# A change to a kernel

A Trainium2 kernel in raw Bass. Each change is traced through the code before it is run; then its result is given, and at the end why.

## The inputs

From the reference program:

~~~python
kernel_name = 'mk_recurrent_d4_jaxref_r8_c0a422'
~~~

The reference program's inputs, by name, type and shape:

~~~text
L0_attn_hidden_states: float32 [2, 1024, 128]
L0_attn_w_q: float32 [32, 128]
L0_attn_w_k: float32 [32, 128]
L0_attn_w_v: float32 [32, 128]
L0_attn_w_o: float32 [128, 32]
L0_attn_gate: float32 [1]
L0_attn_memory: float32 [32, 32]
L0_attn_memory_norm: float32 [32]
L0_ffn_cond: float32 [4, 512, 64]
L0_ffn_mask: float32 [4, 512]
L0_ffn_W_shared: float32 [128, 128]
L0_ffn_W_expert: float32 [128, 128]
L0_ffn_W_gate: float32 [128, 7]
L0_ffn_bias: float32 [128]
L1_attn_W_in: float32 [128, 512]
L1_attn_b_in: float32 [512]
L1_attn_W_xp: float32 [256, 64]
L1_attn_b_xp: float32 [64]
L1_attn_W_dt: float32 [256, 128]
L1_attn_b_dt: float32 [128]
L1_attn_W_out: float32 [256, 128]
L1_attn_b_out: float32 [128]
L1_attn_A_log: float32 [64]
L1_attn_D: float32 [128]
L1_ffn_norm_weight: float32 [128]
L1_ffn_router_w: float32 [8, 128]
L1_ffn_sw1: float32 [128, 512]
L1_ffn_sb1: float32 [512]
L1_ffn_sw2: float32 [512, 128]
L1_ffn_sb2: float32 [128]
L1_ffn_ew1: float32 [8, 128, 512]
L1_ffn_eb1: float32 [8, 512]
L1_ffn_ew2: float32 [8, 512, 128]
L1_ffn_eb2: float32 [8, 128]
L2_attn_w_G: float32 [8, 4, 128]
L2_attn_b_G: float32 [8, 4]
L2_attn_w_K: float32 [8, 64, 128]
L2_attn_w_V: float32 [8, 64, 128]
L2_attn_w_Q: float32 [8, 64, 128]
L2_attn_w_O: float32 [512, 128]
L2_attn_init_K_rec: float32 [4, 32, 64]
L2_attn_init_V_rec: float32 [4, 32, 64]
L2_ffn_W_r: float32 [128, 128]
L2_ffn_W_k: float32 [128, 128]
L2_ffn_W_v: float32 [128, 128]
L2_ffn_mu_r: float32 [128]
L2_ffn_mu_k: float32 [128]
L3_attn_w_qkv: float32 [192, 128]
L3_attn_w_out: float32 [128, 64]
L3_attn_b_out: float32 [128]
L3_ffn_router_w: float32 [16, 128]
L3_ffn_router_bias: float32 [16]
L3_ffn_up_proj: float32 [16, 128, 64]
L3_ffn_gate_proj: float32 [16, 128, 64]
L3_ffn_down_proj: float32 [16, 64, 128]
L3_ffn_sh_gate: float32 [128, 128]
L3_ffn_sh_up: float32 [128, 128]
L3_ffn_sh_down: float32 [128, 128]
~~~

## The kernel

This version passes the check below. Parts that the changes do not touch are left out, as marked.

~~~python
from contextlib import ExitStack
import numpy as np
import concourse.bass as bass
from concourse import mybir
ALU = mybir.AluOpType
ACT = mybir.ActivationFunctionType
AX = mybir.AxisListType
F32 = mybir.dt.float32
BF16 = mybir.dt.bfloat16
U32 = mybir.dt.uint32
B, T, D = 2, 1024, 128
P = 128
GT = 512
G = T // GT
CT = 128
C = GT // CT
# ... lines 17 to 24 left out
SB = 4
# ... lines 26 to 30 left out
def due(name, s):
    return [i for i, slot in enumerate(SLOT[name]) if slot == s]
def group(k):
    return k // NBLK * NSB + k % NBLK // SB
HJ = H1 // P
NH, NE, L, DK = 8, 4, 32, 64
NB = T // L
GB = GT // L
MB = GB // 2
E3, H3 = 16, 64
EP3 = E3 // 2
NEG = -1e30
def blocks_in(k):
# ... lines 44 to 49 stand in the diff
    "queries": [-2, 1, 1, -1, 10, 10, 10, 10],
    "gate_r": [1, 20],
    "gate_k": [4, 15],
# ... lines 53 to 65 left out
    "grown": [-1, -1, 0, 1, 6, 8, 10, 10],
    "base": [-1, 0, 4, 3, 9, 10, 11, 15],
    "weigh_v": [-1, -1, 2, 2, 7, 9, 12, 12],
    "weigh_p": [-1, -1, 5, 8, 9, 11, 14, 13],
# ... lines 70 to 76 stand in the diff
    "route_in3": [19],
    "keys_in3": [19],
    "values_in3": [20],
# ... lines 80 to 96 left out
BESIDE = {0: ("M0.0", "F1"), 1: ("M0.1", "F1"), 2: ("F1",), 3: ("F1",), 4: ("F1",), 5: ("F1",), 6: ("F1",), 7: ("F1",),
          8: ("F1",), 9: ("F1",), 10: ("F1",), 11: ("F1",), 12: ("F1",),
          23: ("M1.0",), 24: ("M1.0", "G0"), 25: ("S1.0", "G0"), 26: ("M1.0", "G0"), 27: ("S1.0", "G0"), 28: ("M1.1",),
# ... lines 100 to 111 stand in the diff
         ("gate", 1)]
SMALL0 = [("mem", DM + 1), ("wo", D)]
PACK1 = [("win", 512), ("wdt", 2 * D), ("wxp", 2 * ST), ("wout", 2 * D), ("rw", E1), ("sw1", H1), ("sw2", HJ * D)]
BIAS1 = [("bin", 4), ("bdt", 1), ("bout", 1), ("dskip", 1), ("wn", 1), ("sb1", HJ), ("sb2", 1), ("eb1", E1 * HJ)]
SMALL1 = [("alog", 1), ("bxp", 1)]
PACK2 = [("wg", 32), ("wkv", NH * 128), ("wq", NH * DK), ("wo", 4 * D), ("init", NE * L),
# ... lines 118 to 124 stand in the diff
def constants():
    k = np.arange(P)
    eye = np.eye(P, dtype=np.float32)
    c = dict(ident=eye, center=eye - np.float32(1 / D), mean=np.full((P, P), 1 / D, np.float32),
# ... lines 129 to 134 left out
    b = dict(ident=eye, above=np.where(k[None] > k[:, None], np.float32(NEG), np.float32(0)))
    return (np.concatenate([c[n].astype(np.float32) for n, _ in CONST], 1),
            np.concatenate([b[n].astype(mybir.dt.np(BF16)) for n, _ in CONSTB], 1))
def columns(pack):
    at, out = 0, {}
# ... lines 140 to 143 left out
class Steps:
    def __init__(self, sem, batch, reached):
        self.sem, self.batch, self.count, self.reached = sem, batch, 0, reached
    def step(self, *milestone, by=1):
        self.count += by
        if milestone:
            self.reached[(self.batch,) + milestone] = (self.sem.name, self.count)
        return self.sem, by
class Names:
    def __init__(self, table, now):
        self.table, self.now = table, now
# ... lines 155 to 158 left out
def four_layers(nc, known, x_in, cf, cb, p0, s0, p1, b1, s1, eb2, ew1, ew2, p2, bg, p3, wout3, out):
    everything = {}
    with ExitStack() as ctx:
        def sb(name, shape, dt=F32):
            return ctx.enter_context(nc.sbuf_tensor(name, shape, dt))
        sems = {}
        def sem(name):
            sems[name] = ctx.enter_context(nc.semaphore(name))
            return sems[name]
        def at_of(b, *milestone):
            name, value = known[(b,) + milestone] if known else ("stores", 16)
            return sems[name], value
        def packed(tile, pack):
            where, _ = columns(pack)
# ... lines 173 to 177 left out
        w1s = sb("w1s", [ST, 2])
        w_eb2 = sb("w_eb2", [P, D])[ST:ST + E1]
        w_ew2 = sb("w_ew2", [P, E1 * H1])
        kvs = w_ew2[:].rearrange("p (k b a d) -> p k b a d", k=4, a=2, d=P)
        v3 = w_ew2[:, 0:2 * C * DK].rearrange("p (c k) -> p c k", k=DK)
        arow = sb("arow", [2 * C * NE, 4, L + 1])
        work = sb("work", [P, GB * 2 * P])
        abc = work[:, 0:3 * NE * 4 * (L + 1)].rearrange("p (r m) -> p r m", r=3)
        ring1 = work[:, 0:2 * T].rearrange("p (r h) -> p r h", r=4)
        fetched = work[:, 2 * T:].rearrange("p (c k d) -> p c k d", k=2, d=P)
        slots_in = [nc.dram_tensor(f"slots_in_{n}", (NB3 * P, D), F32).ap() for n in range(B)]
        slots_out = [nc.dram_tensor(f"slots_out_{n}", (NBLK * P, D), F32).ap() for n in range(B)]
        slots_out3 = [nc.dram_tensor(f"slots_out3_{n}", (NB3 * P, D), F32).ap() for n in range(B)]
# ... lines 191 to 197 stand in the diff
        dest3 = sb("dest3", [P, B, 2, 2 * C], U32)
        block_e3 = sb("block_e3", [P, B, NB3], U32)
        w3t = sb("w3", [P, columns(HERE3)[1]])
        w_out3 = sb("w_out3", [DK, D])
        W0, S0, S1 = packed(w0t, PACK0), packed(w0s, SMALL0), packed(w1s, SMALL1)
        W1 = packed(w1t, PACK1) | packed(w1b, BIAS1)
        W2, W3 = packed(w2t, PACK2), packed(w3t, HERE3)
        const = sb("const", [P, columns(CONST)[1]])
        constb = sb("constb", [P, columns(CONSTB)[1]], BF16)
        K, KB = packed(const, CONST), packed(constb, CONSTB)
        ident = K["ident"]
# ... lines 209 to 234 left out
        def take(shape, parts=P, dt=F32):
            n = int(np.prod(shape))
            words = n if dt == F32 or dt == U32 else (n + 1) // 2
            v = room[0:parts, used[0]:used[0] + words]
            used[0] += words
            ends.append(used[0])
            if dt != F32:
                v = v.bitcast(dt)
            names = "abcdef"[:len(shape)]
            if len(shape) == 1:
                return v
            return v.rearrange(f"p ({' '.join(names)}) -> p {' '.join(names)}", **dict(zip(names, shape)))
# ... lines 247 to 323 left out
        grown = take([2, NE, 4, L + 1])
        base = take([2, NE, 4, L + 1])
# ... lines 326 to 335 left out
        of = xk
# ... lines 337 to 369 left out
        o3 = take([2, GT], DK)
        assert used[0] <= spare_b, (used[0], spare_b)
# ... lines 372 to 380 stand in the diff
        shared3 = [w1t[:, 0:T].rearrange("p (g t) -> p g t", g=G), shared_t]
        mixed3 = [w1t[:, T:2 * T].rearrange("p (g t) -> p g t", g=G), s1out]
        assert max(ends) <= ROOM, ends
        banks = ctx.enter_context(nc.psum_tensor("bank", [P, 8, GT], F32))
        bank = [banks[:, i] for i in range(8)]
        ready = {n: sem(f"loaded_{n}") for n in ("input", "second", "first", "one", "experts", "blank", "two", "three", "down")}
        stores, scattered = sem("stores"), [sem(f"scattered_{n}") for n in range(B)]
        rows_out_sem = [sem(f"rows_out_{i}") for i in range(2)]
        fetched_sem = [sem(f"fetched_{g}") for g in range(G)]
        decays_out = [sem(f"decays_out_{n}") for n in range(B)]
# ... lines 391 to 396 stand in the diff
        rows_in_sem = [sem(f"rows_in_{i}") for i in range(2)]
        once = Steps(sem("once"), 0, everything)
        once_v, once_a = Steps(sem("once_vector"), 0, everything), Steps(sem("once_scalar"), 0, everything)
        prog = {(e, l, b): Steps(sem(f"l{l}_b{b}_{e}"), b, everything) for b in range(B) for l in range(4)
                for e in ("tensor", "vector", "scalar", "gpsimd")}
        prog |= {(e, 4, 0): Steps(sem(f"blocks_{e}"), 0, everything) for e in ("tensor", "vector", "scalar")}
        def gs(g):
            return slice(g * GT, (g + 1) * GT)
        def cs(c):
            return slice(c * CT, (c + 1) * CT)
        def streams(makers, now):
            live = {}
            def advance(name):
                kept = list(now)
                now[:] = [2 if name[0] == "N" else 3 if name[0] in "ERAUBZ" else 1, int(name[1])]
                if name not in live:
                    live[name] = makers[name[0]](*[int(n) for n in name[3:]])
                next(live[name], None)
                now[:] = kept
            return advance
        with nc.Block() as block:
# ... lines 418 to 429 left out
            def _(sp):
                xv = x_in.rearrange("b p t -> (b p) t")
                ov = out.rearrange("b p t -> (b p) t")
                for name, pieces in (
                        ("input", ((const[:], cf), (xs[:, 0], xv[0:P]))),
                        ("second", ((xs[:, 1], xv[P:2 * P]),)),
# ... lines 436 to 439 left out
                    for dst, src in pieces:
                        sp.dma_start(dst, src).then_inc(ready[name], 16)
                sp.wait_ge(*at_of(0, "blank"))
                for n in range(B):
                    sp.dma_start(slots_in[n].rearrange("(b p) d -> p b d", p=P),
                                 work[:].rearrange("p (b d) -> p b d", d=P)).then_inc(ready["blank"], 16)
                for name, pieces in (("two", ((w2t[:], p2), (constb[:], cb))),):
                    for dst, src in pieces:
# ... lines 448 to 459 stand in the diff
                        sp.wait_ge(scattered[n], 16 * 4 * C)
                    if q >= 2:
                        sp.wait_ge(*at_of(0, "tr1", q - 2))
                    lo = q % NSB * SB * P
                    sp.dma_start(rows_in[:, q % 2, 0:len(ks)], slots_in[n][lo:lo + len(ks) * P].rearrange(
                        "(b p) d -> p b d", p=P)).then_inc(rows_in_sem[q % 2], 16)
                sp.wait_ge(ready["blank"], 16 * B)
                for k in range(B * NBLK):
                    n = k // NBLK
                    if k % NBLK == 0:
                        sp.wait_ge(*at_of(n, "block_e"))
                    if k >= 4:
                        sp.wait_ge(*at_of(0, "hb", k - 4, 1))
                    e = nc.values_load(block_e[0:1, n, k % NBLK:k % NBLK + 1], engines=[mybir.EngineType.SP], min_val=0,
                                       max_val=(E1 - 1) * H1)
                    sp.dma_start(ring1[:, k % 4], ew1.rearrange("p e h -> p (e h)")[:, bass.ds(e, H1)]).then_inc(
# ... lines 476 to 482 left out
                def store(n, g):
                    sp.wait_ge(*at_of(n, "x out", g))
                    sp.dma_start(ov[n * P:(n + 1) * P, gs(g)], xs[:, n, gs(g)]).then_inc(stores, 16)
                def put_decays(n):
                    sp.wait_ge(*at_of(n, "arow"))
                    sp.dma_start(decays[n].rearrange("k (e m) -> (k e) m", e=NE),
                                 arow[:].rearrange("p b t -> p (b t)")).then_inc(decays_out[n], 16)
                    sp.wait_ge(decays_out[n], 16)
                def get_decays(n, k):
                    j = n * 2 * C + k
                    if j < 3:
                        sp.wait_ge(*at_of(0, "hb", B * NBLK - 1, 1))
                    else:
                        b, before = divmod(j - 3, 2 * C)
                        sp.wait_ge(*at_of(b, "grown", before))
                        sp.wait_ge(*at_of(b, "base", before))
                    sp.dma_start(abc[:, j % 3], decays[n][k:k + 1].to_broadcast([P, NE * 4 * (L + 1)])).then_inc(
                        decays_in[j % 3], 16)
                def load_rows3(n, q):
                    if q == 0:
                        sp.wait_ge(scattered3[n], 16 * 4 * C)
                    if n or q >= 2:
                        b, before = before3(n, q)
                        sp.wait_ge(*at_of(b, "tr3", before))
                    sp.dma_start(rows_in3[:, q % 2], slots_in[n][q * SB * P:(q + 1) * SB * P].rearrange(
                        "(b p) d -> p b d", p=P)).then_inc(rows_in3_sem[q % 2], 16)
                def store_rows3(n, q):
# ... lines 510 to 530 stand in the diff
                sp.wait_ge(stores, 16 * G * B)
            @block.tensor
            def _(pe):
# ... lines 534 to 536 left out
                def at(*m):
                    return at_of(now[1], *m)
                def step(*m):
                    growing.discard((now[1],) + m)
                    return prog["tensor", now[0], now[1]].step(*m)
                def fresh(ring, *job):
                    while True:
                        i = rings[ring][turn[ring] % len(rings[ring])]
                        turn[ring] += 1
                        if owner.get(i) not in growing:
                            break
                    emptied(i)
                    owner[i] = (now[1],) + job
                    if job[0] in ("ff", "s", "o3", "eo", "pv") or job[0:2] == ("xc", 1) or (ring, job[0]) == ("misc", "xc"):
                        growing.add(owner[i])
                    reached[job + ("bank",)] = i
                    return bank[i]
# ... lines 554 to 565 left out
                def mm(o, lhsT, rhs, start=True, stop=True):
                    return nc.tensor.matmul(o, lhsT, rhs, start=start, stop=stop, skip_group_check=True)
# ... lines 568 to 738 left out
                advance = streams(dict(F=front, S=shared, C=combined, M=mamba, T=tail, N=entry2, G=gathered,
                                       E=lambda: entry3(), R=lambda: rank3(), A=lambda g: attention3(g),
                                       U=lambda g: unit3(g), B=lambda: blocks3(), Z=lambda: tail3()), now)
                def expert_blocks():
# ... lines 743 to 758 left out
                    def second(k):
                        q, n = group(k), k % NBLK % SB
                        if n == 0:
                            eo[0] = fresh("slow", "eo", q)
                        if k == 0:
                            pe.wait_ge(ready["experts"], 16)
                        e = nc.values_load(block_e[0:1, k // NBLK, k % NBLK:k % NBLK + 1], engines=[mybir.EngineType.PE],
                                           min_val=0, max_val=(E1 - 1) * H1)
                        for half in range(2):
                            pe.wait_ge(*at("hidb", k, half))
                            for j in (2 * half, 2 * half + 1):
                                i = mm(eo[0][:, cs(n)], hidb[:, k % 3, j], w_ew2[:, bass.ds(e + j * P, P)],
                                       start=j == 0, stop=j == HJ - 1)
                        i.then_inc(*step("eo_k", k))
                        if k == blocks_of(q)[-1]:
                            reached[("eo", q)] = reached[("eo_k", k)]
                            growing.discard((now[1], "eo", q))
# ... lines 776 to 806 left out
                def layer2():
# ... lines 808 to 811 left out
                    def products(i):
                        o = fresh("misc", "kv2", i)
                        for b in range(2):
                            n = 2 * i + b
                            for j in range(4):
                                last = mm(o[L * j:L * (j + 1), b * 256:(b + 1) * 256], x2[:, n * L:(n + 1) * L],
# ... lines 818 to 872 left out
                    def project(g, half):
# ... lines 874 to 876 left out
                        for j in range(2):
                            pe.wait_ge(*at("yt", 4 * g + 2 * half + j))
                        for j in range(4):
                            i = mm(pv_bank[1][:, t], W2["wo"][:, cs(j)], yt[:, j, t], start=j == 0, stop=j == 3)
                        i.then_inc(*(step("s", 2, g) if half else step()))
                    for s in SLOTS:
# ... lines 883 to 915 left out
                            values_of(i)
                        for i in due("value", s):
# ... lines 918 to 924 stand in the diff
                        i = mm(o[:, c * E3:(c + 1) * E3], xn[3][:, gs(g)][:, cs(c)], W3["rw"])
                    i.then_inc(*step("rt3", g))
                def keys_in3(g, ring):
                    mm(fresh(ring, "qk3", g)[:], W3["wqk"], xn[3][:, gs(g)]).then_inc(*step("qk3", g))
                def values_in3(g, ring):
                    o = fresh(ring, "v3", g)
                    for c in range(C):
                        i = mm(o[:, c * DK:(c + 1) * DK], xn[3][:, gs(g)][:, cs(c)], W3["wv"])
# ... lines 933 to 956 left out
                def attention3(g):
                    def score(c):
# ... lines 959 to 961 left out
                        for k in range(halves):
                            keys = min(GT, (n + 1) * CT - k * GT)
                            o = fresh("quick", "s3", n, k)
                            last = k == halves - 1
# ... lines 966 to 1001 left out
                    for c in range(C):
                        j = nc.tensor.transpose(o[0:DK, cs(c)], ot3[:, g % 2, c], ident[:])
# ... lines 1004 to 1006 left out
                    mm(fresh("slow", "s", 3, g)[:], w_out3[:], o3[:, g]).then_inc(*step("s", 3, g))
                def unit3(g):
                    xg = xn[3][:, gs(g)]
                    mm(fresh("quick", "gate3", g)[:], W3["shg"], xg).then_inc(*step("gate3", g))
                    mm(fresh("quick", "up3", g)[:], W3["shu"], xg).then_inc(*step("up3", g))
                    yield
                    pe.wait_ge(*at("hh3", g))
# ... lines 1014 to 1022 stand in the diff
                        for i in range(SB):
# ... lines 1024 to 1059 stand in the diff
                    for g in range(G):
                        pe.wait_ge(*at("acc3", g))
                        o = fresh("slow", "rt3b", g)
                        for c in range(C):
                            i = nc.tensor.transpose(o[:, cs(c)], acc3[now[1]][:, g * C + c], ident[:])
                        i.then_inc(*step("rt3b", g))
                        yield
                for n in range(B):
                    now[1] = n
                    pe.wait_ge(ready["second" if n else "input"], 16 if n else 32)
# ... lines 1070 to 1075 left out
                pe.wait_ge(ready["first"], 16 * 5)
# ... lines 1077 to 1082 left out
                pe.wait_ge(ready["one"], 32)
# ... lines 1084 to 1094 left out
            def _(act):
                now = [0, 0]
                reached = Names(everything, now)
                def at(*m):
                    return at_of(now[1], *m)
                def held(*job):
                    return known.get((now[1],) + job + ("bank",), 0)
                def psum(*job):
                    return bank[held(*job)]
                def step(*m):
                    return prog["scalar", now[0], now[1]].step(*m)
                def after(*needs):
                    s = s_now()
                    if not s.count and now[0]:
                        s = prog["scalar", now[0] - 1, now[1]]
                    if s.count:
                        act.wait_ge(s.sem, s.count)
                    for m in needs:
                        act.wait_ge(*at(*m))
                def fn(o, i, f, bias=0.0, scale=1.0, **kw):
                    return nc.scalar.activation(o, i, f, bias=bias, scale=scale, **kw)
                def square(l, g):
                    after(("xc", l, g))
                    if l:
                        before = BEFORE[l, now[1]]
# ... lines 1120 to 1183 left out
                def front():
# ... lines 1185 to 1203 left out
                    fn(pr[:], psum("rt1")[:, 0:2 * C * E1].rearrange("p (c k) -> p c k", k=E1), ACT.Exp,
                       scale=-1.0).then_inc(*step("rt1", "read"))
# ... lines 1206 to 1275 left out
                def tail():
# ... lines 1277 to 1284 left out
                    for g in range(G):
                        act.wait_ge(*at("u", g))
                        fn(acc[:, g * C:(g + 1) * C].rearrange("p c k -> p (c k)"), shared_t[:, g], ACT.Tanh,
                           scale=0.5).then_inc(*step("tz", 1, g))
# ... lines 1289 to 1306 left out
                advance = streams(dict(F=front, S=shared, C=combined, M=mamba, T=tail, N=entry2, G=gathered,
# ... lines 1308 to 1336 left out
                def gates():
# ... lines 1338 to 1345 left out
                    fn(arow[:, :, 1:L + 1], psum("g2")[0:2 * C * NE, 256:256 + P].rearrange("p (b t) -> p b t", t=L), ACT.Relu,
                       scale=-1.0, bias=1.0).then_inc(*step("arow"))
                def layer2():
                    def queries(i):
                        after(("q2", i), ("s2", MB - 1) if i >= 4 else ("chains",))
                        fn(qf[:, :, i % 4], psum("q2", i)[:].rearrange("p (l q) -> p l q", q=L), ACT.Copy,
                           scale=DK ** -0.5).then_inc(*step("qf", i))
# ... lines 1353 to 1457 left out
                def rank3():
                    n = now[1]
                    for g in range(G):
# ... lines 1461 to 1465 left out
                        fn(tok3[:, g * C:(g + 1) * C], psum("tok3", g)[:].rearrange("p (c k) -> p c k", k=P),
                           ACT.Copy).then_inc(*step("tok3", g, "read"))
                    yield
                def attention3(g):
# ... lines 1470 to 1484 left out
                    def turned(c):
                        n = g * C + c
                        halves = (n + 4) // 4
                        for k in range(halves):
                            kc = min(4, n + 1 - 4 * k)
                            after(("pt3", n, k), *([("pv3", n - 1, (n + 3) // 4 - 1)] if n else []))
                            fn(pt3[:, k, 0:kc], psum("pt3", n, k)[:, 0:kc * CT].rearrange(
                                "p (a b) -> p a b", b=CT), ACT.Copy).then_inc(*step("pt3_s", n, k))
# ... lines 1493 to 1500 left out
                    fn(o3[:, g], psum("ob3", g)[0:DK], ACT.Copy).then_inc(*step("o3_s", g))
                    reached[("ob3", g, "read")] = reached[("o3_s", g)]
                def unit3(g):
                    after(("gate3", g))
                    fn(tg3[:, g], psum("gate3", g)[:], ACT.Tanh, scale=0.5).then_inc(*step("tg3", g))
                    yield
                    after(("ff", 3, g))
                    fn(shared3[now[1]][:, g], psum("ff", 3, g)[:], ACT.Copy).then_inc(*step("ff", 3, g, "read"))
# ... lines 1509 to 1538 stand in the diff
                    for g in range(G):
                        act.wait_ge(fetched3_sem[n][g], 16 * 2 * C)
                        act.wait_ge(*at("w3"))
                        if not n:
                            act.wait_ge(scattered3[1], 16 * 4 * C)
                        for c in range(g * C, (g + 1) * C):
                            fn(acc3[n][:, c], fetched3[n][:, c, 0], ACT.Copy, scale=w3s[:, n, c, 2:3]).then_inc(
                                *step("acc3_1", g))
                        yield
                    for g in range(G):
                        act.wait_ge(*at("u3", g))
                        fn(acc3[n][:, g * C:(g + 1) * C].rearrange("p c k -> p (c k)"), shared3[n][:, g], ACT.Tanh,
                           scale=0.5).then_inc(*step("tz", 3, g))
# ... lines 1552 to 1565 left out
            def _(dve):
# ... lines 1567 to 1569 left out
                def at(*m):
                    return at_of(now[1], *m)
                def held(*job):
                    return known.get((now[1],) + job + ("bank",), 0)
                def psum(*job):
                    return bank[held(*job)]
                def step(*m):
                    return prog["vector", now[0], now[1]].step(*m)
                def after(*needs):
                    s = prog["vector", now[0], now[1]]
                    if not s.count and now[0]:
                        s = prog["vector", now[0] - 1, now[1]]
                    if s.count:
                        dve.wait_ge(s.sem, s.count)
                    for m in needs:
                        dve.wait_ge(*at(*m))
# ... lines 1586 to 1925 left out
                advance = streams(dict(F=front, S=shared, C=nothing, M=mamba, T=tail, N=entry2, G=nothing,
# ... lines 1927 to 1986 left out
                def shift(g):
                    after(*([("v2", 0)] if g else []))
                    now_, before = xn[2][:, gs(g)], xn_a[:, g * GT:(g + 1) * GT]
# ... lines 1990 to 1996 left out
                def layer2():
# ... lines 1998 to 2002 left out
                    def from_init(k):
                        dve.wait_ge(decays_in[(now[1] * 2 * C + k) % 3], 16 * ((now[1] * 2 * C + k) // 3 + 1))
                        after(("pads", k))
                        v.tensor_tensor_scan(base[:, k % 2].rearrange("p e b t -> p (e b t)"), abc[:, (now[1] * 2 * C + k) % 3],
                                             inits[:, k % 2].rearrange("p e b t -> p (e b t)"),
                                             0.0, ALU.mult, ALU.add).then_inc(*step("base", k))
# ... lines 2009 to 2041 left out
                    for s in SLOTS:
# ... lines 2043 to 2050 left out
                        for i in due("base", s):
# ... lines 2052 to 2054 left out
                        for i in due("route3", s):
                            for _ in range((1, 2, 2, 5)[i]):
                                next(routed, None)
                        for i in due("gated", s):
                            after(("r2", i, "read"), ("v2", i))
# ... lines 2060 to 2066 stand in the diff
                        for i in due("add", s):
                            add(i)
# ... lines 2069 to 2075 left out
                    for _ in routed:
# ... lines 2077 to 2114 left out
                def rank3():
# ... lines 2116 to 2118 left out
                    for k in range(2):
                        v.tensor_tensor(oh3[:, k], io.to_broadcast([P, 2 * C, E3]),
                                        idf3[:, :, k:k + 1].to_broadcast([P, 2 * C, E3]), ALU.is_equal).then_inc(*step())
# ... lines 2122 to 2157 left out
                    v.tensor_scalar(block_f3[:], block_f3[:], float(E3 - 1), None, ALU.min).then_inc(*step())
                    after()
                    v.tensor_scalar(block_e3[:, n], block_f3[:], float(2 * H3), None, ALU.mult).then_inc(*step("block_e3"))
                def attention3(g):
# ... lines 2162 to 2192 left out
                    v.tensor_scalar(mixed3[now[1]][:, g], psum("s", 3, g)[:], W3["bout"], 0.5, ALU.add, ALU.mult).then_inc(
# ... lines 2194 to 2201 left out
                    reached[("up3", g, "read")] = reached[("hh3", g)]
                    yield
# ... lines 2204 to 2230 stand in the diff
                    def weighed(g):
                        dve.wait_ge(fetched3_sem[n][g], 16 * 2 * C)
# ... lines 2233 to 2273 left out
            def _(pool):
                now = [1, 0]
                def at(*m):
                    return at_of(now[1], *m)
                def step(*m):
                    return prog["gpsimd", now[0], now[1]].step(*m)
# ... lines 2280 to 2329 left out
                def tail3():
# ... lines 2331 to 2333 left out
                    for c in range(2 * C):
                        for k in range(2):
                            pool.indirect_dma_start(fetched3[n][:, c, k], None, slots_out3[n],
                                                    bass.IndirectOffsetOnAxis(dest3[:, n, k, c:c + 1], 0)).then_inc(
                                                        fetched3_sem[n][c // C], 16)
                    yield
                advance = streams(dict(F=front, S=nothing, C=nothing, M=mamba, T=nothing, N=nothing, G=gathered,
# ... lines 2341 to 2355 left out
                def layer2():
                    def pads(k):
                        if k >= 2:
                            pool.wait_ge(*at("base", k - 2))
                        elif now[1]:
                            pool.wait_ge(*at_of(0, "base", 2 * C - 2 + k))
                        nc.gpsimd.tensor_copy(inits[:, k % 2, :, :, 0], W2["init"][:, 16 * k:16 * k + 16].rearrange(
                            "p (b e) -> p e b", e=NE)).then_inc(*step("pads", k))
                    def weigh(k):
                        pool.wait_ge(*at("grown", k))
# ... lines 2366 to 2384 left out
                    for s in SLOTS:
# ... lines 2386 to 2391 left out
                        for i in due("normed", s):
                            normed(i)
# ... lines 2394 to 2408 stand in the diff
                    advance(name)
    return everything
def kernel(**inputs):
# ... lines 2412 to 2460 left out
    _, known = build({})
    nc, _ = build(known)
    r = run(nc, [given], core_ids=[0])
    return np.ascontiguousarray(r.results[0]["out_x"].transpose(0, 2, 1))
~~~

## The check

Each version is built for the chip and then run in the instruction-level simulator with its race detector on. The run must end, and the outputs must be finite and agree with the reference within bounds. A version can fail by a data race, a semaphore race, a deadlock, NaN or inf, wrong values, a read of memory that it has not written, or a refusal by the build. The simulator fills memory that was never written with NaN and refuses most reads of bytes that still belong to an earlier tile.

## Change 1, to the kernel above

~~~diff
--- before.py
+++ after.py
@@ -44,6 +44,7 @@
     return range(4 * k + 1 if k else 0, 4 * k + 5)
 NB3 = 2 * T // P + E3
 NQ3 = NB3 // SB
+RING3 = 3
 def before3(n, q):
     return divmod(n * NQ3 + q - 2, NQ3)
 SLOT = {
@@ -70,7 +71,6 @@
     "add": [1, 1, 4, 7, 9, 11, 13, 15],
     "pad": [-2, 1, 2, 4, 8, 11, 11, 12],
     "gather": [0, 2, 3, 4],
-    "scatter": [0, 2, 3, 4],
     "centre3": [17],
     "variance3": [18],
     "norm3": [18],
@@ -100,12 +100,12 @@
           29: ("M1.1", "M1.0"), 30: ("C1",), 31: ("T0",), 32: ("M1.1", "T0"), 33: ("T0",), 34: ("M1.1", "T0"),
           35: ("T0",), 36: ("M1.0", "S1.0", "N0"), 37: ("S1.1", "N0"), 38: ("M1.1",), 39: ("S1.1", "N0"), 40: ("M1.0",),
           41: ("S1.1", "N0"), 42: ("M1.1", "N0"), 44: ("N0",)}
-BETWEEN = ("T1", "E0", "T1", "A0.0", "E0", "T1", "A0.0", "T1", "E0", "A0.0", "T1", "E0", "A0.0", "N1", "A0.0", "N1", "R0",
-           "A0.0", "N1", "A0.0", "A0.1", "N1", "A0.0", "R0", "A0.1", "A0.0", "N1", "R0", "A0.1", "U0.0", "N1", "A0.1", "U0.0",
-           "A0.1", "U0.1", "A0.1", "U0.1", "A0.1", "A0.1", "A0.1")
+BETWEEN = ("T1", "E0", "T1", "E0", "A0.0", "T1", "E0", "A0.0", "R0", "T1", "E0", "A0.0", "R0", "T1", "A0.0", "R0", "A0.0", "N1",
+           "A0.0", "N1", "A0.1", "A0.0", "N1", "A0.1", "A0.0", "N1", "A0.1", "U0.0", "N1", "A0.1", "U0.0", "N1",
+           "A0.1", "U0.1", "A0.1", "U0.1", "A0.1", "A0.1")
 FINAL = ("E1", "B0", "A1.0", "E1", "B0", "A1.0", "E1", "R1", "B0", "A1.0", "R1", "E1", "A1.0", "B0", "R1", "A1.0", "B0", "A1.0",
-         "B0", "U1.0", "A1.0", "B0", "U1.0", "A1.0", "B0", "A1.0", "U1.1", "B0", "U1.1", "B0", "B0", "A1.1", "B1", "A1.1", "B1", "A1.1",
-         "B1", "B1", "B1", "B1", "B1", "B1", "B1", "B1", "B1", "Z0", "A1.1", "Z0", "A1.1", "Z0", "A1.1", "Z0", "A1.1", "Z0", "A1.1",
+         "B0", "U1.0", "A1.0", "B0", "U1.0", "A1.0", "B0", "A1.0", "U1.1", "B0", "U1.1", "B0", "A1.1", "B1", "A1.1", "B1", "A1.1",
+         "B1", "B1", "B1", "B1", "B1", "B1", "B1", "B1", "Z0", "A1.1", "Z0", "A1.1", "Z0", "A1.1", "Z0", "A1.1", "Z0", "A1.1",
          "A1.1", "Z1", "Z1", "Z1", "Z1", "Z1")
 BEFORE = {(1, 0): (0, 0), (1, 1): (1, 0), (2, 0): (1, 1), (3, 0): (2, 0), (2, 1): (3, 0), (3, 1): (2, 1)}
 PACK0 = [("wqk", 2 * DM), ("wkvg", KVG), ("wsh", D), ("wex", D), ("bias", 1), ("mnorm", DM),
@@ -118,7 +118,7 @@
          ("wr", D), ("wk", D), ("wv", D), ("mur", 1), ("muk", 1)]
 PACK3 = [("wqk", 2 * DK), ("wv", DK), ("bout", 1), ("rw", E3), ("rb", E3), ("gate", E3 * H3), ("up", E3 * H3),
          ("down", EP3 * D), ("shg", D), ("shu", D), ("shd", D)]
-HERE3 = [*PACK3[0:5], ("pair", E3 * 2 * H3), *PACK3[8:]]
+HERE3 = [*PACK3[0:5], *PACK3[8:]]
 CONST = [("ident", P), ("center", P), ("mean", P), ("causal", P), ("ones", P), ("iota", NB3), ("older", L * NE),
          ("older_t", L), ("newer_t", L), ("onset", NE * 4 * (L + 1))]
 CONSTB = [("ident", P), ("above", P)]
@@ -191,7 +191,10 @@
         decays = [nc.dram_tensor(f"decays_{n}", (2 * C, NE * 4 * (L + 1)), F32).ap() for n in range(B)]
         w2t = sb("w2", [P, columns(PACK2)[1]])
         w_bg = sb("w_bg", [P, 32])
-        w_down3 = work[0:H3, 0:2 * T]
+        pairs3 = nc.dram_tensor("pairs3", (P, E3 * 2 * H3), F32).ap()
+        downs3 = nc.dram_tensor("downs3", (H3, E3 * P), F32).ap()
+        ring_pair = sb("ring_pair", [P, RING3, SB, 2, H3])
+        ring_down = sb("ring_down", [P, RING3, SB // 2, P])
         tok3 = work[:, 2 * T:3 * T].rearrange("p (c d) -> p c d", d=P)
         rows_in3 = work[:, 3 * T:].rearrange("p (q b d) -> p q b d", q=2, d=P)
         w3s = sb("w3s", [P, B, 2 * C, 4])
@@ -372,9 +375,9 @@
         used[0] = KEPT
         cols3 = take([2, SB * P])
         rows_out3 = take([2, SB, P])
-        tgb3 = take([2, SB, H3])
-        hb3 = take([2, SB, H3])
-        hhb3 = take([2, SB * P], H3)
+        tgb3 = take([2, SB * H3])
+        hb3 = take([2, SB * H3])
+        hhb3 = take([2, SB * H3])
         fetched3 = [w_ew2[:, 2 * T:].rearrange("p (c k d) -> p c k d", k=2, d=P), take([2 * C, 2, P])]
         acc3 = [work[:, 2 * T:3 * T].rearrange("p (c d) -> p c d", d=P), acc]
         assert used[0] <= L2_LOW, (used[0], L2_LOW)
@@ -391,6 +394,7 @@
         decays_in = [sem(f"decays_in_{i}") for i in range(3)]
         first_in = [sem(f"first_in_{i}") for i in range(4)]
         scattered3 = [sem(f"scattered3_{n}") for n in range(B)]
+        ring3_sem = [sem(f"ring3_{i}") for i in range(RING3)]
         rows_in3_sem = [sem(f"rows_in3_{i}") for i in range(2)]
         rows_out3_sem = [sem(f"rows_out3_{i}") for i in range(2)]
         fetched3_sem = [[sem(f"fetched3_{n}_{g}") for g in range(G)] for n in range(B)]
@@ -448,12 +452,28 @@
                         sp.dma_start(dst, src).then_inc(ready[name], 16)
                 given3 = packed(p3, PACK3)
                 head, shared = columns(PACK3[0:5])[1], columns(PACK3[8:])[1]
-                pair = W3["pair"].rearrange("p (e a h) -> p e a h", a=2, h=H3)
                 sp.dma_start(w3t[:, 0:head], p3[:, 0:head]).then_inc(ready["three"], 16)
-                for i, name in enumerate(("gate", "up")):
-                    sp.dma_start(pair[:, :, i], given3[name].rearrange("p (e h) -> p e h", h=H3)).then_inc(ready["three"], 16)
                 sp.dma_start(w3t[:, -shared:], p3[:, -shared:]).then_inc(ready["three"], 16)
                 sp.dma_start(w_out3[:], wout3).then_inc(ready["three"], 16)
+                def order_weights3():
+                    for i, name in enumerate(("gate", "up")):
+                        sp.dma_start(pairs3.rearrange("p (e a h) -> p e a h", a=2, h=H3)[:, :, i],
+                                     given3[name].rearrange("p (e h) -> p e h", h=H3)).then_inc(ready["down"], 16)
+                    for i in range(2):
+                        sp.dma_start(downs3.rearrange("h (e a d) -> h e a d", a=2, d=P)[:, :, i], given3["down"][
+                            i * H3:(i + 1) * H3].rearrange("h (e d) -> h e d", d=P)).then_inc(ready["down"], 16)
+                def load_weights3(n, q):
+                    j = n * NQ3 + q
+                    if j >= RING3:
+                        sp.wait_ge(*at_of((j - RING3) // NQ3, "eo3", (j - RING3) % NQ3))
+                    for i in range(SB):
+                        e = nc.values_load(block_e3[0:1, n, q * SB + i:q * SB + i + 1], engines=[mybir.EngineType.SP],
+                                           min_val=0, max_val=(E3 - 1) * P)
+                        half = slice(i % 2 * H3, (i % 2 + 1) * H3)
+                        sp.dma_start(ring_pair[:, j % RING3, i].rearrange("p a h -> p (a h)"),
+                                     pairs3[:, bass.ds(e, P)]).then_inc(ring3_sem[j % RING3], 16)
+                        sp.dma_start(ring_down[half, j % RING3, i // 2], downs3[:, bass.ds(e, P)]).then_inc(
+                            ring3_sem[j % RING3], 16)
                 def load_rows(q):
                     n, ks = q // NSB, blocks_of(q)
                     if q % NSB == 0:
@@ -510,21 +530,21 @@
                     sp.wait_ge(*at_of(n, "rows_out3", q))
                     sp.dma_start(slots_out3[n][q * SB * P:(q + 1) * SB * P].rearrange("(b p) d -> p b d", p=P),
                                  rows_out3[:, q % 2]).then_inc(rows_out3_sem[q % 2], 16)
+                order_weights3()
                 for n in range(B):
                     put_decays(n)
                     for k in range(2 * C):
                         get_decays(n, k)
-                for m in ("grown", "base"):
-                    sp.wait_ge(*at_of(1, m, 2 * C - 1))
-                for i in range(2):
-                    sp.dma_start(w_down3.rearrange("h (e a d) -> h e a d", a=2, d=P)[:, :, i],
-                                 given3["down"][i * H3:(i + 1) * H3].rearrange("h (e d) -> h e d", d=P)).then_inc(ready["down"], 16)
+                sp.wait_ge(ready["down"], 16 * 4)
                 for n in range(B):
-                    for q in range(NQ3 + 5):
+                    for q in range(NQ3 + 4):
+                        if q == 0:
+                            sp.wait_ge(*at_of(n, "block_e3"))
                         if q < NQ3:
+                            load_weights3(n, q)
                             load_rows3(n, q)
-                        if q >= 5:
-                            store_rows3(n, q - 5)
+                        if q >= 4:
+                            store_rows3(n, q - 4)
                 for n in range(B):
                     for g in range(G):
                         store(n, g)
@@ -918,7 +938,7 @@
                             value(i)
                 def route_in3(g, ring):
                     if g == 0:
-                        pe.wait_ge(ready["three"], 16 * 5)
+                        pe.wait_ge(ready["three"], 16 * 3)
                     pe.wait_ge(*at("xn", 3, g))
                     o = fresh(ring, "rt3", g)
                     for c in range(C):
@@ -1014,9 +1034,6 @@
                     mm(fresh("slow", "ff", 3, g)[:], W3["shd"], hh3[:, g]).then_inc(*step("ff", 3, g))
                 def blocks3():
                     n = now[1]
-                    def expert(q, i):
-                        return nc.values_load(block_e3[0:1, n, q * SB + i:q * SB + i + 1], engines=[mybir.EngineType.PE],
-                                              min_val=0, max_val=(E3 - 1) * 2 * H3)
                     def turned(q):
                         o = fresh("slow", "tr3", q)
                         pe.wait_ge(rows_in3_sem[q % 2], 16 * ((n * NQ3 + q) // 2 + 1))
@@ -1024,36 +1041,31 @@
                             j = nc.tensor.transpose(o[:, cs(i)], rows_in3[:, q % 2, i], ident[:])
                         j.then_inc(*step("tr3", q))
                     def first(q):
-                        o = fresh("quick", "pair3", q)
+                        og, ou = fresh("quick", "gate3b", q), fresh("quick", "up3b", q)
+                        j = n * NQ3 + q
+                        pe.wait_ge(ring3_sem[j % RING3], 16 * 2 * SB * (j // RING3 + 1))
                         pe.wait_ge(*at("cols3", q))
-                        for i in range(SB):
-                            e = expert(q, i)
-                            j = mm(o[:, cs(i)], cols3[:, q % 2, cs(i)], W3["pair"][:, bass.ds(e, 2 * H3)])
-                        j.then_inc(*step("pair3", q))
-                    def inner(q):
-                        o = fresh("quick", "ht3", q)
-                        pe.wait_ge(*at("hb3", q))
-                        for i in range(SB):
-                            j = nc.tensor.transpose(o[0:H3, cs(i)], hb3[:, q % 2, i], ident[:])
-                        j.then_inc(*step("ht3", q))
+                        for p in range(SB // 2):
+                            for a, o in enumerate((og, ou)):
+                                for i in (2 * p, 2 * p + 1):
+                                    last = mm(o[i % 2 * H3:(i % 2 + 1) * H3, cs(p)], ring_pair[:, j % RING3, i, a],
+                                              cols3[:, q % 2, cs(i)])
+                        last.then_inc(*step("up3b", q))
                     def second(q):
-                        o = fresh("slow", "eo3", q)
+                        outs = [fresh("slow", "eo3_" + side, q) for side in ("even", "odd")]
                         pe.wait_ge(*at("hhb3", q))
                         for i in range(SB):
-                            e = expert(q, i)
-                            j = mm(o[:, cs(i)], hhb3[:, q % 2, cs(i)], w_down3[:, bass.ds(e, P)])
-                        j.then_inc(*step("eo3", q))
-                    if not n:
-                        pe.wait_ge(ready["down"], 32)
-                    for i in range(NQ3 + 3):
+                            half = slice(i % 2 * H3, (i % 2 + 1) * H3)
+                            last = mm(outs[i % 2][:, cs(i // 2)], hhb3[half, q % 2, cs(i // 2)],
+                                      ring_down[half, (n * NQ3 + q) % RING3, i // 2])
+                        last.then_inc(*step("eo3", q))
+                    for i in range(NQ3 + 2):
                         if i < NQ3:
                             turned(i)
                         if 1 <= i <= NQ3:
                             first(i - 1)
-                        if 2 <= i <= NQ3 + 1:
-                            inner(i - 2)
-                        if i >= 3:
-                            second(i - 3)
+                        if i >= 2:
+                            second(i - 2)
                         yield
                 def tail3():
                     yield
@@ -1509,30 +1521,22 @@
                 def blocks3():
                     n = now[1]
                     act.wait_ge(*at_of(1, "x", 3, 1))
-                    for i in range(NQ3 + 2):
+                    for i in range(NQ3 + 1):
                         if i < NQ3:
                             after(("tr3", i))
                             if n or i >= 2:
                                 b, q = before3(n, i)
-                                act.wait_ge(*at_of(b, "pair3", q))
+                                act.wait_ge(*at_of(b, "up3b", q))
                             fn(cols3[:, i % 2], psum("tr3", i)[:], ACT.Copy).then_inc(*step("cols3", i))
                             reached[("tr3", i, "read")] = reached[("cols3", i)]
-                        if 1 <= i <= NQ3:
+                        if i:
                             q = i - 1
-                            after(("pair3", q))
+                            after(("up3b", q))
                             if n or q >= 2:
                                 b, before = before3(n, q)
-                                act.wait_ge(*at_of(b, "hb3", before))
-                            fn(tgb3[:, q % 2], psum("pair3", q)[:].rearrange("p (b k) -> p b k", b=SB)[:, :, 0:H3], ACT.Tanh,
-                               scale=0.5).then_inc(*step("tgb3", q))
-                        if i >= 2:
-                            q = i - 2
-                            after(("ht3", q))
-                            if n or q >= 2:
-                                b, before = before3(n, q)
-                                act.wait_ge(*at_of(b, "eo3", before))
-                            fn(hhb3[:, q % 2], psum("ht3", q)[0:H3], ACT.Copy).then_inc(*step("hhb3", q))
-                            reached[("ht3", q, "read")] = reached[("hhb3", q)]
+                                act.wait_ge(*at_of(b, "gate3b", before, "read"))
+                            fn(tgb3[:, q % 2], psum("gate3b", q)[:, 0:SB * H3], ACT.Tanh, scale=0.5).then_inc(
+                                *step("tgb3", q))
                         yield
                 def tail3():
                     n = now[1]
@@ -2060,7 +2064,7 @@
                             v.scalar_tensor_tensor(of[:], tr[:], 1.0, psum("v2", i)[:], ALU.add, ALU.mult).then_inc(*step("of", i))
                             reached[("v2", i, "read")] = reached[("of", i)]
                         for i in due("norm3", s):
-                            dve.wait_ge(ready["three"], 16 * 5)
+                            dve.wait_ge(ready["three"], 16 * 3)
                             norm(3, i)
                         for i in due("grown", s):
                             grow(i)
@@ -2204,27 +2208,28 @@
                 def blocks3():
                     n = now[1]
                     yield
-                    for i in range(1, NQ3 + 3):
+                    for i in range(1, NQ3 + 2):
                         if i <= NQ3:
                             q = i - 1
-                            pair = psum("pair3", q)[:].rearrange("p (b a k) -> p b a k", b=SB, a=2)
-                            h = hb3[:, q % 2]
                             after(("tgb3", q))
+                            v.scalar_tensor_tensor(hb3[:, q % 2], tgb3[:, q % 2], 1.0, psum("gate3b", q)[:, 0:SB * H3], ALU.add,
+                                                   ALU.mult).then_inc(*step("gate3b", q, "read"))
+                            after()
                             if n or q >= 2:
                                 b, before = before3(n, q)
-                                dve.wait_ge(*at_of(b, "ht3", before))
-                            v.scalar_tensor_tensor(h, tgb3[:, q % 2], 1.0, pair[:, :, 0], ALU.add, ALU.mult).then_inc(*step())
-                            after()
-                            v.scalar_tensor_tensor(h, h, 0.5, pair[:, :, 1], ALU.mult, ALU.mult).then_inc(*step("hb3", q))
-                            reached[("pair3", q, "read")] = reached[("hb3", q)]
-                        if i >= 3:
-                            q = i - 3
+                                dve.wait_ge(*at_of(b, "eo3", before))
+                            v.scalar_tensor_tensor(hhb3[:, q % 2], hb3[:, q % 2], 0.5, psum("up3b", q)[:, 0:SB * H3], ALU.mult,
+                                                   ALU.mult).then_inc(*step("hhb3", q))
+                            reached[("up3b", q, "read")] = reached[("hhb3", q)]
+                        if i >= 2:
+                            q = i - 2
                             after(("eo3", q))
                             if n or q >= 2:
                                 dve.wait_ge(rows_out3_sem[q % 2], 16 * ((n * NQ3 + q) // 2))
-                            v.tensor_copy(rows_out3[:, q % 2], psum("eo3", q)[:].rearrange(
-                                "p (b d) -> p b d", d=P)).then_inc(*step("rows_out3", q))
-                            reached[("eo3", q, "read")] = reached[("rows_out3", q)]
+                            for a, side in enumerate(("even", "odd")):
+                                v.tensor_copy(rows_out3[:, q % 2, a::2], psum("eo3_" + side, q)[:, 0:SB // 2 * P].rearrange(
+                                    "p (b d) -> p b d", d=P)).then_inc(*step("rows_out3", q))
+                                reached[("eo3_" + side, q, "read")] = reached[("rows_out3", q)]
                         yield
                 def tail3():
                     n = now[1]
@@ -2394,15 +2399,14 @@
                         for i in due("gather", s):
                             if not now[1]:
                                 advance("G1")
-                        for i in due("scatter", s):
-                            if now[1]:
-                                advance("R0")
                 now[:] = [2, 0]
                 pool.wait_ge(ready["two"], 32)
                 pool.wait_ge(*at_of(1, "sh", 1))
                 nc.gpsimd.memset(inits[:], 0.0).then_inc(*step("inits"))
                 pool.wait_ge(*at("inits"))
                 layer2()
+                for _ in range(C):
+                    advance("R0")
                 now[:] = [2, 1]
                 layer2()
                 for name in ("R1", "R1", "R1", "R1", "Z0", "Z1"):
~~~

### Trace

1. Hunks, in diff order.
 - `RING3 = 3` is added, and SLOT "scatter" is removed.
 - BETWEEN is reordered. FINAL drops one B0 and one B1.
 - HERE3 loses "pair". `w_down3` (over work) is replaced by DRAM `pairs3` and `downs3` plus SBUF `ring_pair` and `ring_down`.
 - tgb3, hb3 and hhb3 are reshaped. `ring3_sem[0..2]` is added.
 - SP: weight ordering through DRAM, the per-block loader `load_weights3`, store lag 5 to 4, and the wait for grown/base of batch 1 dropped. ready["three"] goes from 5 DMAs to 3.
 - PE: banks gate3b/up3b (quick) and eo3_even/eo3_odd (slow); the hidden-layer transposes are gone.
 - ACT and DVE blocks3 are rewritten. Pool runs R0 four times before the second layer2.

2. Weight layout. `columns(PACK3[0:5])` and `PACK3[8:]` are still the head and tail of w3t, now adjacent.
 - Three DMAs (head, tail, w_out3) increment ready["three"]. Both waiters ask for `16 * 3`, so the count agrees.
 - pairs3 is [128, 2048]: expert e occupies columns 128e..128e+127, gate 64 then up 64.
 - downs3 is [64, 2048]: the view (e 8, a 2, d 128) puts the half-row block i of group e at column (2e+i)*128, again expert*128.
 - block_e3 is `min(E3-1)` times `2 * H3` = 128, so max_val 15*128 = 1920 plus 128 ends exactly at 2048. No access runs out of bounds.

3. Who writes pairs3/downs3 before the first read? `order_weights3()` issues four DMAs on ready["down"], and `sp.wait_ge(ready["down"], 16 * 4)` precedes the block loop. The Trainium skill's DMA page says two DMAs on one queue are unordered and that the full count means landed; 64 is the full count of all four. Closed.

4. Ring trips. j = 8n+q, NB3 = 32, NQ3 = 8.
 - Each j issues 4*2 = 8 DMAs, 128 counts. j=0 uses slot 0 and PE waits 128. j=3 uses slot 0 and waits 256. j=15 uses slot 0 and waits 768.
 - Can counts from j+3 satisfy the wait for j? `load_weights3` first waits eo3 of j-3. That step follows second(j-3), itself behind first(j-3), which waited for the full count. No mixing.
 - eo3 also orders both ring_pair and ring_down reads ahead of the overwrite, since matmuls complete in program order. At n=1, q=0, j=8 waits (0, "eo3", 5). Right.
 - The register load follows `at_of(n, "block_e3")`.

5. PE operands.
 - first: lhsT [128, 64], rhs [128, 128], output [64, 128] at partition 0 or 64. The operands span all rows, so the two outputs of one bank differ only in column tile, which the PSUM page of the Trainium skill allows.
 - second: lhsT and rhs both start at partition 0 (even i) or 64 (odd i), K = 64. These are different row tiles of one tiling mode, and such row tiles may not write one bank and quadrant at once. Do they? `outs[i % 2]` sends even to eo3_even and odd to eo3_odd, separate fresh banks. i=0 and i=2 share both bank and row tile.
 - Every matmul is start and stop together, so cleared written-bits of a neighbour do no harm.

6. Values. first leaves h on partitions and rows on columns. For i=3: partitions 64-127, columns 128-255. second reads `hhb3[half, q % 2, cs(1)]` with ring_down[64:128, slot, 1], block 3's down weights. DVE copies the odd bank to `rows_out3[:, q % 2, 1::2]`, blocks 1 and 3. The expression (tanh(g/2)+1)*g*0.5*u matches the former one. Each vector instruction has one PSUM tensor input.

7. Buffer reuse.
 - cols3(i) waits up3b(i-2). tgb3(q) waits gate3b read(q-2), and DVE itself waited tgb3, so both readers of the gate bank are done at that mark.
 - hhb3(q) waits eo3(q-2). hb3 is written and read by DVE with `after()` between.
 - rows_out3 is stepped twice for one name; `step` overwrites the mark, so SP waits for the second copy. The even bank's read mark is the first copy's count, taken inside the loop. Right.

8. Deadlock at a middle trip i.
 - PE: turned(i), first(i-1), second(i-2).
 - ACT: cols3(i) needs up3b(i-2), issued in PE trip i-1; then tgb3(i-1).
 - DVE: hhb3(i-1) needs eo3(i-3), PE trip i-1; then rows_out3(i-2) needs store(i-4), issued in SP trip i.
 - SP trip i waits eo3(i-3) and tr3(i-2), both from earlier PE trips.
 - With two slow banks, eo3_odd(i-2) would follow tr3(i), freed by cols3(i), which needs only up3b(i-2). No cycle. Last SP trip 11 stores 7. Ring sizes are left out.

9. Stream trip counts. blocks3 on PE yields NQ3+2 = 10; DVE 1+9 = 10; ACT 9. FINAL now has B0 5+5 = 10 and B1 2+8 = 10. Enough.
 - BETWEEN: T1 5, E0 4, R0 3, N1 6, U0.x 2 each, as before.
 - A0.0 goes from 9 to 8 and A0.1 from 9 to 8, while FINAL keeps 9 for A1.0 and A1.1. Does attention3 need nine resumptions? Its loops and yields are left out, so this remains a real risk: a missing last trip would leave ("s", 3, g) unnamed. It cannot be called a fault from printed lines.

10. R0 moved earlier: now after three E0 and three T1. Can R0 start before the fourth E0? FINAL shows E1, E1, E1, R1, R1, E1, an earlier mix of the same generators, so one trip of R after three of E is feasible.
 - tok3 covers work[2T:3T], part of `fetched`, which T1 reads for batch 1. If tail is built like tail3, PE yields once, then waits acc(0) and acc(1) on trips 2 and 3; R0's transposes and the ACT copy behind them come after that. tail's lines are left out, so this is probable rather than proved.

11. Dropped wait on grown/base of batch 1. It guarded w_down3 in work[0:2T], where abc occupies 0..1583. Nothing is now loaded there. rows_in3 at work[3T:] is loaded after `get_decays(1, 7)`, which waits grown(1, 4), well after T1. Closed.

12. Pool. The four R0 trips match the four of the old scatter list. They sit between the layer2 calls. BETWEEN holds N1, the entry of layer2 batch 1, so R0's producers should not need Pool's later pads. Its placement is left out.

13. Space. w3t loses 2048 words. The rings add 1536 + 768 = 2304. Net growth is 1 KiB per partition, and the take region shrinks by 512 words. The total cannot be formed.

14. Weighing. The riskiest new access is the ring overwrite, closed by `at_of((j - RING3) // NQ3, "eo3", ...)`; the row-tile bank hazard is closed by `outs[i % 2]`. No printed line yields a failure. What remains open is the ninth attention trip and R0's overlap with T1. The forecast is a pass.

Verdict before the run: it passes the check (chance of passing: 71 in 100).

### Result

The version passed the check. It also gave the right result on a Trainium2 chip.

## Why change 1 passed

A near version failed with a data race:

~~~text
PsumBankConflict: PSUM bank conflict (core 0): PE WRITE(bank) and the earlier PE WRITE(bank) both use PSUM bank 5, partitions 0-31, and nothing orders them: the earlier instruction is PE instruction #2065 and engine PE is only synchronized with PE instructions through #2044. PSUM collision: two Tensor Engine matmuls from different row tiles (stationary operands at SBUF partitions 0 and 64, tiling mode 64x128) write the same PSUM bank quadrant (partitions 0-127 and 0-127) without ordering. The PE array runs different row tiles of one tiling mode concurrently; on trn2 this is NRT error 1004 (PSUM_COLLISION) at 4 or more fp32 columns per matmul and silently wrong sums at 1-2 columns.
[cut]
~~~

From that version to this one:

~~~diff
--- before.py
+++ after.py
@@ -1053,9 +1053,9 @@
                         last.then_inc(*step("up3b", q))
                     def second(q):
-                        o = fresh("slow", "eo3", q)
+                        outs = [fresh("slow", "eo3_" + side, q) for side in ("even", "odd")]
                         pe.wait_ge(*at("hhb3", q))
                         for i in range(SB):
                             half = slice(i % 2 * H3, (i % 2 + 1) * H3)
-                            last = mm(o[:, cs(i)], hhb3[half, q % 2, cs(i // 2)],
+                            last = mm(outs[i % 2][:, cs(i // 2)], hhb3[half, q % 2, cs(i // 2)],
                                       ring_down[half, (n * NQ3 + q) % RING3, i // 2])
                         last.then_inc(*step("eo3", q))
@@ -2227,7 +2227,8 @@
                             if n or q >= 2:
                                 dve.wait_ge(rows_out3_sem[q % 2], 16 * ((n * NQ3 + q) // 2))
-                            v.tensor_copy(rows_out3[:, q % 2], psum("eo3", q)[:].rearrange(
-                                "p (b d) -> p b d", d=P)).then_inc(*step("rows_out3", q))
-                            reached[("eo3", q, "read")] = reached[("rows_out3", q)]
+                            for a, side in enumerate(("even", "odd")):
+                                v.tensor_copy(rows_out3[:, q % 2, a::2], psum("eo3_" + side, q)[:, 0:SB // 2 * P].rearrange(
+                                    "p (b d) -> p b d", d=P)).then_inc(*step("rows_out3", q))
+                                reached[("eo3_" + side, q, "read")] = reached[("rows_out3", q)]
                         yield
                 def tail3():
~~~

The place where the change could most easily break is `second(q)`. Even blocks contract over partitions 0-63 and odd blocks over 64-127, because `half = slice(i % 2 * H3, (i % 2 + 1) * H3)` slices both `hhb3` and `ring_down`. With K = 64 these are two row tiles, which the PE array runs concurrently. The PSUM page of the Trainium skill says that different row tiles may not access one PSUM bank at the same time, and the message states the same rule.

The line that keeps it right is `outs = [fresh("slow", "eo3_" + side, q) for side in ("even", "odd")]`, used as `outs[i % 2]`: each row tile has a bank of its own.

The near version had one `o = fresh("slow", "eo3", q)` and wrote `o[:, cs(i)]` for all four blocks. Disjoint columns did not help, since the conflict is per bank and quadrant. Its message names stationary operands at partitions 0 and 64, tiling mode 64x128, both writing bank 5. The earlier write is PE instruction #2065, while PE is synchronized with PE instructions only through #2044, so nothing orders the later write behind it. That the pair lies in `second` follows from the 64-row operands and the differing lines.

DVE then gathers two banks with `rows_out3[:, q % 2, a::2]` and marks each side read. In `first` the operands span 128 rows, so only column tiles differ there.

The trace in hindsight. The forecast was right. Step 5 decided it: it asked whether the two row tiles share a bank and closed on `outs[i % 2]`, exactly what separates the near version.

The counts of step 9 hold: the old BETWEEN has A0.0 and A0.1 nine times each, the new one eight times each, against nine each of A1.0 and A1.1 in FINAL.

The pass settles the doubts of step 9 about attention trips and of step 10 about R0 beside T1. Steps 8, 9, 10 and 12 rested partly on left-out lines; step 10 argued from an assumed likeness of tail to tail3.

To carry over. When a matmul is packed by halves of the contraction rows, check that stationary operands starting at different partitions write different PSUM banks where nothing orders the writes; separate columns of one bank are not enough.
